# Vector-engine order inside the tile step: activation rounding, next-tile block maximum and second half of the gated product

A Trainium2 kernel in raw Bass, reviewed for correctness before it was run.

## The reference

~~~python
import numpy as np
import jax
import jax.numpy as jnp
def _softmax(x, axis=-1):
    return jax.nn.softmax(x, axis=axis)
def _gelu(x):
    return jax.nn.gelu(x, approximate=True)
def _silu(x):
    return jax.nn.silu(x)
def _sigmoid(x):
    return jax.nn.sigmoid(x)
def _layernorm(x, axis=-1, eps=1e-05):
    m = jnp.mean(x, axis=axis, keepdims=True)
    v = jnp.var(x, axis=axis, keepdims=True)
    return (x - m) / jnp.sqrt(v + eps)
def _scatter_add(tgt, idx, src, axis=0):
    return tgt.at[idx].add(src)
def _segment_sum(src, seg, n):
    return jax.ops.segment_sum(src, seg, n)
kernel_name = 'mk_prb_d1_jaxref_r4_01b6f6'
def setup_inputs(seed: int=0):
    np.random.seed(seed)
    _w = jnp.asarray
    def _L0_attn_setup():
        import jax, jax.numpy as jnp
        import numpy as np
        import math
        HIDDEN = 256
        HEADS = 8
        HEAD = HIDDEN // HEADS
        B, S = (2, 512)
        SCALE_BASE = 128
        EPS = 1e-05
        def _xpos(x, downscale=False):
            d = x.shape[-1]
            s = x.shape[-2]
            half = d // 2
            scale_vec = (jnp.arange(0, d, 2, dtype=jnp.float32) + 0.4 * d) / (1.4 * d)
            pos = jnp.arange(s, dtype=jnp.float32)
            scale = scale_vec[None, :] ** (pos[:, None] / SCALE_BASE)
            inv_freq = 1.0 / 10000.0 ** (jnp.arange(half, dtype=jnp.float32) / half)
            ang = pos[:, None] * inv_freq[None, :]
            sin, cos = (jnp.sin(ang), jnp.cos(ang))
            if downscale:
                scale = 1.0 / scale
            sinp = jnp.repeat(sin * scale, 2, axis=-1)
            cosp = jnp.repeat(cos * scale, 2, axis=-1)
            x1, x2 = (x[..., ::2], x[..., 1::2])
            rot = jnp.stack([-x2, x1], axis=-1).reshape(x.shape)
            return x * cosp + rot * sinp
        def _gammas(h):
            return 1.0 - jnp.exp(jnp.linspace(math.log(1.0 / 32), math.log(1.0 / 128), h)).astype(jnp.float32)
        key = jax.random.key(seed)
        ks = jax.random.split(key, 6)
        X = jax.random.normal(ks[0], (B, S, HIDDEN), dtype=jnp.float32)
        W_Q = jax.random.normal(ks[1], (HEADS, HIDDEN, HEAD), dtype=jnp.float32) / HIDDEN
        W_K = jax.random.normal(ks[2], (HEADS, HIDDEN, HEAD), dtype=jnp.float32) / HIDDEN
        W_V = jax.random.normal(ks[3], (HEADS, HIDDEN, HEAD), dtype=jnp.float32) / HIDDEN
        W_G = jax.random.normal(ks[4], (HIDDEN, HIDDEN), dtype=jnp.float32) / HIDDEN
        W_O = jax.random.normal(ks[5], (HIDDEN, HIDDEN), dtype=jnp.float32) / HIDDEN
        gn_weight = jnp.ones((HIDDEN,), dtype=jnp.float32)
        gn_bias = jnp.zeros((HIDDEN,), dtype=jnp.float32)
        return dict(X=X, W_Q=W_Q, W_K=W_K, W_V=W_V, W_G=W_G, W_O=W_O, gn_weight=gn_weight, gn_bias=gn_bias)
    _L0_attn_in = _L0_attn_setup()
    def _L0_ffn_setup():
        import jax, jax.numpy as jnp
        import numpy as np
        BLOCK = 16
        _GRID = jnp.array([0.0, 0.5, 1.0, 1.5, 2.0, 3.0, 4.0, 6.0], dtype=jnp.float32)
        _MID = jnp.array([0.25, 0.75, 1.25, 1.75, 2.5, 3.5, 5.0], dtype=jnp.float32)
        def fp4_quant_dequant(x):
            shape = x.shape
            xb = x.reshape(shape[:-1] + (shape[-1] // BLOCK, BLOCK))
            scale = jnp.max(jnp.abs(xb), axis=-1, keepdims=True) / 6.0
            scale = jnp.maximum(scale, jnp.float32(1e-12))
            xn = xb / scale
            idx = jnp.searchsorted(_MID, jnp.abs(xn))
            q = _GRID[idx] * jnp.sign(xn) * scale
            return q.reshape(shape)
        def fp4_linear(x, w):
            xq = fp4_quant_dequant(x)
            wq = fp4_quant_dequant(w)
            return jnp.einsum('bsk,nk->bsn', xq, wq)
        key = jax.random.key(seed)
        k1, k2, k3, k4 = jax.random.split(key, 4)
        H, I = (256, 704)
        x = jax.random.normal(k1, (4, 1024, H), dtype=jnp.float32)
        w_gate = jax.random.normal(k2, (I, H), dtype=jnp.float32) * 0.02
        w_up = jax.random.normal(k3, (I, H), dtype=jnp.float32) * 0.02
        w_down = jax.random.normal(k4, (H, I), dtype=jnp.float32) * 0.02
        return {'x': x, 'w_gate': w_gate, 'w_up': w_up, 'w_down': w_down}
    _L0_ffn_in = _L0_ffn_setup()
    _d = {'L0_attn_X': _L0_attn_in['X'], 'L0_attn_W_Q': _L0_attn_in['W_Q'], 'L0_attn_W_K': _L0_attn_in['W_K'], 'L0_attn_W_V': _L0_attn_in['W_V'], 'L0_attn_W_G': _L0_attn_in['W_G'], 'L0_attn_W_O': _L0_attn_in['W_O'], 'L0_attn_gn_weight': _L0_attn_in['gn_weight'], 'L0_attn_gn_bias': _L0_attn_in['gn_bias'], 'L0_ffn_w_gate': _L0_ffn_in['w_gate'], 'L0_ffn_w_up': _L0_ffn_in['w_up'], 'L0_ffn_w_down': _L0_ffn_in['w_down']}
    _x0 = _d['L0_attn_X']
    _d['L0_attn_X'] = jax.random.normal(jax.random.fold_in(jax.random.key(seed), 1), (8, 1024, 256), dtype=_x0.dtype)
    del _x0
    return _d
def reference(L0_attn_X, L0_attn_W_Q, L0_attn_W_K, L0_attn_W_V, L0_attn_W_G, L0_attn_W_O, L0_attn_gn_weight, L0_attn_gn_bias, L0_ffn_w_gate, L0_ffn_w_up, L0_ffn_w_down):
    def _L0_attn_ref(X, W_Q, W_K, W_V, W_G, W_O, gn_weight, gn_bias):
        import jax, jax.numpy as jnp
        import numpy as np
        import math
        HIDDEN = 256
        HEADS = 8
        HEAD = HIDDEN // HEADS
        B, S = (2, 512)
        SCALE_BASE = 128
        EPS = 1e-05
        def _xpos(x, downscale=False):
            d = x.shape[-1]
            s = x.shape[-2]
            half = d // 2
            scale_vec = (jnp.arange(0, d, 2, dtype=jnp.float32) + 0.4 * d) / (1.4 * d)
            pos = jnp.arange(s, dtype=jnp.float32)
            scale = scale_vec[None, :] ** (pos[:, None] / SCALE_BASE)
            inv_freq = 1.0 / 10000.0 ** (jnp.arange(half, dtype=jnp.float32) / half)
            ang = pos[:, None] * inv_freq[None, :]
            sin, cos = (jnp.sin(ang), jnp.cos(ang))
            if downscale:
                scale = 1.0 / scale
            sinp = jnp.repeat(sin * scale, 2, axis=-1)
            cosp = jnp.repeat(cos * scale, 2, axis=-1)
            x1, x2 = (x[..., ::2], x[..., 1::2])
            rot = jnp.stack([-x2, x1], axis=-1).reshape(x.shape)
            return x * cosp + rot * sinp
        def _gammas(h):
            return 1.0 - jnp.exp(jnp.linspace(math.log(1.0 / 32), math.log(1.0 / 128), h)).astype(jnp.float32)
        b, s, _ = X.shape
        h, _, dv = W_V.shape
        Q = _xpos(jnp.einsum('bse,hed->bhsd', X, W_Q))
        K = _xpos(jnp.einsum('bse,hed->bhsd', X, W_K), downscale=True)
        V = jnp.einsum('bse,hed->bhsd', X, W_V)
        gam = _gammas(h)
        n = jnp.arange(s)
        diff = n[:, None] - n[None, :]
        mask = diff >= 0
        D = jnp.where(mask[None], gam[:, None, None] ** jnp.where(mask, diff, 0)[None].astype(jnp.float32), 0.0)
        scores = jnp.einsum('bhsd,bhtd->bhst', Q, K) * D[None]
        Y = jnp.einsum('bhst,bhtv->bhsv', scores, V)
        Y = jnp.transpose(Y, (0, 2, 1, 3))
        mu = Y.mean(-1, keepdims=True)
        var = Y.var(-1, keepdims=True)
        Yn = ((Y - mu) / jnp.sqrt(var + EPS)).reshape(b, s, h * dv) * gn_weight + gn_bias
        gate = X @ W_G
        gate = gate * jax.nn.sigmoid(gate)
        return gate * Yn @ W_O
    def _L0_ffn_ref(x, w_gate, w_up, w_down):
        import jax, jax.numpy as jnp
        import numpy as np
        BLOCK = 16
        _GRID = jnp.array([0.0, 0.5, 1.0, 1.5, 2.0, 3.0, 4.0, 6.0], dtype=jnp.float32)
        _MID = jnp.array([0.25, 0.75, 1.25, 1.75, 2.5, 3.5, 5.0], dtype=jnp.float32)
        def fp4_quant_dequant(x):
            shape = x.shape
            xb = x.reshape(shape[:-1] + (shape[-1] // BLOCK, BLOCK))
            scale = jnp.max(jnp.abs(xb), axis=-1, keepdims=True) / 6.0
            scale = jnp.maximum(scale, jnp.float32(1e-12))
            xn = xb / scale
            idx = jnp.searchsorted(_MID, jnp.abs(xn))
            q = _GRID[idx] * jnp.sign(xn) * scale
            return q.reshape(shape)
        def fp4_linear(x, w):
            xq = fp4_quant_dequant(x)
            wq = fp4_quant_dequant(w)
            return jnp.einsum('bsk,nk->bsn', xq, wq)
        gate = fp4_linear(x, w_gate)
        y = fp4_linear(x, w_up)
        h = jax.nn.silu(gate) * y
        return fp4_linear(h, w_down)
    x = L0_attn_X
    xn = _layernorm(x, axis=-1)
    x = x + _L0_attn_ref(xn, L0_attn_W_Q, L0_attn_W_K, L0_attn_W_V, L0_attn_W_G, L0_attn_W_O, L0_attn_gn_weight, L0_attn_gn_bias) + _L0_ffn_ref(xn, L0_ffn_w_gate, L0_ffn_w_up, L0_ffn_w_down)
    return x
_drawn_inputs = setup_inputs
def setup_inputs(seed=0):
    import zlib
    import numpy as np
    out = dict(_drawn_inputs(seed))
    spreads = {'L0_attn_gn_weight': (1.0, 0.6), 'L0_attn_gn_bias': (0.0, 0.8)}
    factors = {'L0_attn_W_Q': 8.0,
     'L0_attn_W_K': 8.0,
     'L0_attn_W_V': 8.0,
     'L0_attn_W_G': 8.0,
     'L0_attn_W_O': 8.0}
    for name, (base, spread) in spreads.items():
        noise = np.random.default_rng([zlib.crc32(name.encode()), seed]).standard_normal(out[name].shape)
        drawn = base * np.exp(spread * noise) if base else spread * noise
        out[name] = jnp.asarray(drawn.astype(out[name].dtype))
    for name, factor in factors.items():
        out[name] = (out[name] * factor).astype(out[name].dtype)
    return out
~~~

## The kernel before

This version passed the check below.

Parts that the change does not touch are left out, as marked.

~~~python
import math
from contextlib import ExitStack
import numpy as np
import concourse.bass as bass
from concourse import mybir
F32 = mybir.dt.float32
F16 = mybir.dt.float16
BF16 = mybir.dt.bfloat16
F32R = mybir.dt.float32r
ALU = mybir.AluOpType
ACT = mybir.ActivationFunctionType
AX_X = mybir.AxisListType.X
P = 128
B, S, D = 8, 1024, 256
H, HD = 8, 32
G = 2
HG = H // G
F = 704
FH = F // 2
CHUNKS = S // P
TILES = B * CHUNKS
KD = D // P
KF = -(-F // P)
FL = F - (KF - 1) * P
NW = 2 * F // P
BLOCK = 16
SLOTS = 8
EPS = 1e-5
SCALE_BASE = 128
GROW = 2.0**22 * 16 / 15
LEAST = 2.0**22 * (1 + 2.0**-7)
DOWN = 1 - 2.0**-23
def tables():
# ... lines 34 to 46 left out
    causal = np.tile((np.arange(P)[None, :] >= np.arange(P)[:, None])[:, None, :], (1, G, 1))
    return dict(cos=by_chunk(cos), sin=by_chunk(sin), causal=causal.reshape(P, G * P), ident=np.eye(P))
def block_kernel(nc, x, w_q, w_k, w_v, w_g, w_o, gn_w, gn_b, w_gate, w_up, w_down, cos_d, sin_d,
# ... lines 50 to 52 left out
    with ExitStack() as ctx:
        def sb(name, shape, dt=F32):
            return ctx.enter_context(nc.sbuf_tensor(name, shape, dt))
        def sem(name):
            return ctx.enter_context(nc.semaphore(name))
# ... lines 58 to 83 left out
        NBW = (NW * D + KD * F) // BLOCK
# ... lines 85 to 91 left out
        x_shift = sb("x_shift", [P, 1])
        xn = sb("xn", [P, 2, D])
        x_max = sb("x_max", [P, D // BLOCK])
        x_scale = sb("x_scale", [P, D // BLOCK])
        x_inv = sb("x_inv", [P, D // BLOCK])
# ... lines 97 to 117 left out
        zT = sb("zT", [P, KD, P])
        silu = sb("silu", [P, 2, FH])
        h = sb("h", [P, F])
        h_max = sb("h_max", [P, F // BLOCK])
# ... lines 122 to 131 left out
        bank0 = ctx.enter_context(nc.psum_tensor("bank0", [P, 512], F32))
        bank1 = ctx.enter_context(nc.psum_tensor("bank1", [P, 512], F32))
        quad = ctx.enter_context(nc.psum_tensor("quad", [P, HG, 512], F32))
        bank6 = ctx.enter_context(nc.psum_tensor("bank6", [P, 512], F32))
        bank7 = ctx.enter_context(nc.psum_tensor("bank7", [P, 512], F32))
# ... lines 137 to 139 left out
        b_gate = [bank[2], bank[4]]
        b_up = [bank[3], bank[5]]
        b_hT = [bank[2], bank[3]]
        b_out = bank[4]
# ... lines 144 to 166 left out
        x_shifted = stage("x_shifted")
        x_scaled = stage("x_scaled", 4)
        x_round = stage("x_round", 3)
        xT_low = stage("xT_low")
# ... lines 171 to 174 left out
        z_mul = stage("z_mul")
        h_mul = stage("h_mul", 2)
        h_scaled = stage("h_scaled", 4)
        h_round = stage("h_round", 3)
# ... lines 179 to 183 left out
        h_divided = stage("h_divided")
        x_normed = stage("x_normed")
        x_abs = stage("x_abs")
        xT_high = stage("xT_high")
# ... lines 188 to 193 left out
        affine = stage("affine", KD)
        silus = stage("silus", 2)
        h_abs = stage("h_abs")
        hT_high = stage("hT_high", 2)
# ... lines 198 to 212 left out
        def step_upto(name, i):
            return upto(name, i + 2)
        def exists(n):
            return 0 <= n < TILES
        def blocks(ap):
            return ap.rearrange("p (b k) -> p b k", k=BLOCK)
        def heads(ap):
# ... lines 220 to 241 left out
        def _(sp):
# ... lines 243 to 251 left out
            def step(i):
                if exists(i - 1):
                    sp.wait_ge(summed, upto("summed", i - 1))
                    if i >= 2:
                        sp.wait_ge(stored, upto("stored", i - 2))
                    sp.dma_start(out_t[(i - 1) * P:i * P, :], y_out[:, (i - 1) % 2, :]).then_inc(stored, 16)
                if i + AHEAD < TILES:
                    load(i + AHEAD)
            tile, rest = divmod(F, P)
            load(0)
            sp.dma_start(raw_gu[:, 0:4, :], tiles_of(w_gate, 0, 4 * P)).then_inc(w_landed[0], 16)
            sp.dma_start(raw_gu[:, 4:tile, :], tiles_of(w_gate, 4 * P, tile * P)).then_inc(w_landed[1], 16)
            sp.dma_start(raw_gu[0:rest, tile, :], w_gate[tile * P:F, :]).then_inc(w_landed[1], 16)
            sp.dma_start(raw_gu[rest:P, tile, :], w_up[0:P - rest, :]).then_inc(w_landed[1], 16)
            sp.dma_start(raw_gu[:, tile + 1:8, :], tiles_of(w_up, P - rest, 8 * P - F)).then_inc(w_landed[1], 16)
            load(1)
            sp.dma_start(raw_gu[:, 8:NW, :], tiles_of(w_up, 8 * P - F, F)).then_inc(w_landed[2], 16)
            load(2)
            for r in range(KD):
                sp.dma_start(raw[:, NW * D + r * F:NW * D + (r + 1) * F],
                             w_down[r * P:(r + 1) * P, :]).then_inc(w_landed[GU_PARTS + r], 16)
            for n in range(3, AHEAD):
                load(n)
            for i in range(TILES + 1):
                step(i)
            sp.wait_ge(stored, upto("stored", TILES - 1))
        @block.gpsimd
        def _(pool):
            pool.memset(power[:], -0.5).then_inc(cleared, 1)
            pool.memset(moments[:], 1.0).then_inc(cleared, 1)
            pool.memset(state[:], 0.0).then_inc(cleared, 1)
            pool.wait_ge(cleared, 3)
            def step(i):
                pool.wait_ge(var_ready, step_upto("var_ready", i))
                if exists(i + 1):
                    pool.wait_ge(x_normed, upto("x_normed", i + 1))
                pool.tensor_tensor(rstd[:], var_eps[:], power[:], ALU.pow).then_inc(rstd_ready, 1)
                if exists(i):
                    pool.wait_ge(rope, upto("rope", i))
                    pool.tensor_tensor(qk[:], qk_cos[:], qk_sin[:], ALU.add).then_inc(rope_add, 1)
                    pool.wait_ge(h_scaled, upto("h_scaled", i))
                    pool.tensor_tensor(blocks(h_quot[:]), blocks(h[:]), spread(h_inv[:]),
                                       ALU.mult).then_inc(h_divided, 1)
                if exists(i + 2):
                    pool.wait_ge(x_scaled, upto("x_scaled", i + 2))
                    pool.tensor_tensor(blocks(x_quot[:]), blocks(xn[:, i % 2, :]), spread(x_inv[:]),
                                       ALU.mult).then_inc(x_divided, 1)
            def divide(n):
                cols, scales = PARTS[n], slice(PARTS[n].start // BLOCK, PARTS[n].stop // BLOCK)
                pool.wait_ge(w_scaled[n], 4)
                pool.tensor_tensor(blocks(raw[:, cols]), blocks(raw[:, cols]), spread(w_inv[:, scales]),
                                   ALU.mult).then_inc(w_divided, 1)
            def round_off(n):
                cols, at = PARTS[n], slice(PARTS[n].start // BLOCK, PARTS[n].stop // BLOCK)
                pool.wait_ge(w_abs, n + 1)
                pool.tensor_scalar(w_magic[:, cols], w_magic[:, cols], LEAST, None, ALU.max).then_inc(w_rounded[n], 1)
                pool.wait_ge(w_rounded[n], 1)
                pool.tensor_tensor(raw[:, cols], raw[:, cols], w_magic[:, cols], ALU.add).then_inc(w_rounded[n], 1)
                pool.wait_ge(w_rounded[n], 2)
                pool.tensor_tensor(w_grid[:, cols], raw[:, cols], w_magic[:, cols],
                                   ALU.subtract).then_inc(w_rounded[n], 1)
                pool.wait_ge(w_rounded[n], 3)
                pool.tensor_tensor(blocks(raw[:, cols]), blocks(w_grid[:, cols]), spread(w_scale[:, at]),
                                   ALU.mult).then_inc(w_rounded[n], 1)
            step(-2)
            divide(0)
            step(-1)
            divide(1)
            divide(2)
            pool.wait_ge(qkvg_high, 1)
            pool.tensor_tensor(w_qkvg_lo[:], w_qkvg[:], w_qkvg_hi[:].bitcast(F32), ALU.subtract).then_inc(qkvg_low, 1)
            divide(3)
            divide(4)
            round_off(3)
            for i in range(TILES + 1):
                step(i)
        @block.vector
        def _(dve):
            def bounds(n):
                return PARTS[n], slice(PARTS[n].start // BLOCK, PARTS[n].stop // BLOCK)
            def scale(*parts):
                for n in parts:
                    cols, at = bounds(n)
                    dve.wait_ge(w_landed[n], 16 * PART_LOADS[n])
                    dve.tensor_reduce(w_inv[:, at], blocks(raw[:, cols]), AX_X, ALU.max,
                                      apply_absolute_value=True).then_inc(w_scaled[n], 1)
                for n in parts:
                    cols, at = bounds(n)
                    dve.wait_ge(w_scaled[n], 1)
                    dve.tensor_scalar(w_scale[:, at], w_inv[:, at], 1.0 / 6.0, 1e-12,
                                      ALU.mult, ALU.max).then_inc(w_scaled[n], 1)
                for n in parts:
                    cols, at = bounds(n)
                    dve.wait_ge(w_scaled[n], 2)
                    dve.reciprocal(w_inv[:, at], w_scale[:, at]).then_inc(w_scaled[n], 1)
                for n in parts:
                    cols, at = bounds(n)
                    dve.wait_ge(w_scaled[n], 3)
                    dve.tensor_scalar(w_inv[:, at], w_inv[:, at], DOWN, None, ALU.mult).then_inc(w_scaled[n], 1)
            def round_off(*parts):
                for n in parts:
                    cols, at = bounds(n)
                    dve.wait_ge(w_abs, n + 1)
                    dve.scalar_tensor_tensor(raw[:, cols], w_magic[:, cols], LEAST, raw[:, cols],
                                             ALU.max, ALU.subtract).then_inc(w_rounded[n], 2)
                for n in parts:
                    cols, at = bounds(n)
                    dve.wait_ge(w_rounded[n], 2)
                    dve.scalar_tensor_tensor(w_grid[:, cols], w_magic[:, cols], LEAST, raw[:, cols],
                                             ALU.max, ALU.subtract).then_inc(w_rounded[n], 1)
                for n in parts:
                    cols, at = bounds(n)
                    dve.wait_ge(w_rounded[n], 3)
                    dve.tensor_tensor(blocks(raw[:, cols]), blocks(w_grid[:, cols]), spread(w_scale[:, at]),
                                      ALU.mult).then_inc(w_rounded[n], 1)
            def low_parts(n):
                for k, (hi, lo, src) in enumerate(weight_groups(n)):
                    dve.wait_ge(w_high, sum(PART_GROUPS[:n]) + k + 1)
                    dve.tensor_tensor(lo, src, hi.bitcast(F32), ALU.subtract).then_inc(w_low, 1)
            def centre_values():
                dve.wait_ge(c_landed, 16 * CONSTS)
                w_val = lambda k: heads(w_qkvg[:, k, 2 * D:3 * D])
                for k in range(KD):
                    dve.tensor_reduce(v_total[:, k * H:(k + 1) * H], w_val(k), AX_X, ALU.add).then_inc(v_centred, 1)
                for k in range(KD):
                    dve.wait_ge(v_centred, k + 1)
                    dve.scalar_tensor_tensor(w_val(k), spread(v_total[:, k * H:(k + 1) * H], HD), -1.0 / HD, w_val(k),
                                             ALU.mult, ALU.add).then_inc(v_centred, 1)
            def step(i):
                here, last, ahead = exists(i), exists(i - 1), exists(i + 2)
                u = i % CHUNKS
                if ahead:
                    dve.wait_ge(x_stats, upto("x_stats", i + 2, 1))
                    if i == -2:
                        dve.wait_ge(cleared, 3)
                    dve.bn_aggr(moments[:, 0:2], stats[:]).then_inc(x_stats, 1)
                if last:
                    dve.wait_ge(squared, upto("squared", i - 1))
                    dve.tensor_reduce(moments[:, 2:], heads(y_sq[:]), AX_X, ALU.add).then_inc(y_sum, 1)
                if i >= -2:
                    if ahead:
                        dve.wait_ge(x_stats, upto("x_stats", i + 2))
                    if last:
                        dve.wait_ge(y_sum, upto("y_sum", i - 1))
                    dve.tensor_scalar(var_eps[:], moments[:, 1:], EPS, None, ALU.add).then_inc(var_ready, 1)
                if last:
                    dve.wait_ge(h_round, upto("h_round", i - 1, 2))
                    if i >= 2:
                        dve.wait_ge(h_turned, upto("h_turned", i - 2))
                    dve.tensor_tensor(blocks(hq[:]), blocks(h_grid[:]), spread(h_scale[:]),
                                      ALU.mult).then_inc(h_round, 1)
                if here:
                    dve.wait_ge(qk_ready, upto("qk_ready", i))
                    if i == 0:
                        dve.wait_ge(tables_landed, 16 * 2)
                    if i >= 1:
                        dve.wait_ge(rope_add, upto("rope_add", i - 1))
                    dve.tensor_tensor(pairs(qk_cos[:]), pairs(b_qk), spread(cos[:, u, :], 2), ALU.mult).then_inc(rope, 1)
                    dve.tensor_tensor(pairs(qk_sin[:]), pairs(b_qk)[:, :, ::-1], pairs(sin[:, u, :]),
                                      ALU.mult).then_inc(rope, 1)
                if exists(i + 3):
                    dve.wait_ge(loaded, upto("loaded", i + 3))
                    dve.bn_stats(stats[:], x_in[:, (i + 3) % SLOTS, :]).then_inc(x_stats, 1)
                if ahead:
                    dve.wait_ge(rstd_ready, step_upto("rstd_ready", i))
                    dve.scalar_tensor_tensor(x_shift[:], moments[:, 0:1], -1.0, rstd[:, 0:1],
                                             ALU.mult, ALU.mult).then_inc(x_shifted, 1)
                if here:
                    dve.wait_ge(silus, upto("silus", i, 1))
                    if i >= 1:
                        dve.wait_ge(h_divided, upto("h_divided", i - 1))
                    dve.tensor_tensor(h[:, 0:FH], silu[:, 0, :], b_up[0][:, 0:FH], ALU.mult).then_inc(h_mul, 1)
                if last:
                    dve.wait_ge(rstd_ready, step_upto("rstd_ready", i))
                    if i >= 2:
                        dve.wait_ge(z_turned, upto("z_turned", i - 2))
                    dve.tensor_tensor(heads(y_hat[:]), heads(b_y[:, 0:D]), spread(rstd[:, 1:], HD),
                                      ALU.mult).then_inc(y_normed, 1)
                if exists(i + 1):
                    dve.wait_ge(x_abs, upto("x_abs", i + 1))
                    dve.scalar_tensor_tensor(x_diff[:], x_magic[:], LEAST, x_quot[:],
                                             ALU.max, ALU.subtract).then_inc(x_round, 1)
                    dve.wait_ge(x_round, upto("x_round", i + 1, 1))
                    dve.scalar_tensor_tensor(x_grid[:], x_magic[:], LEAST, x_diff[:],
                                             ALU.max, ALU.subtract).then_inc(x_round, 1)
                    dve.wait_ge(x_round, upto("x_round", i + 1, 2))
                    if i >= 0:
                        dve.wait_ge(x_turned, upto("x_turned", i))
                    dve.tensor_tensor(blocks(xq[:]), blocks(x_grid[:]), spread(x_scale[:]),
                                      ALU.mult).then_inc(x_round, 1)
                if ahead:
                    dve.wait_ge(x_normed, upto("x_normed", i + 2))
                    dve.tensor_reduce(x_max[:], blocks(xn[:, i % 2, :]), AX_X, ALU.max,
                                      apply_absolute_value=True).then_inc(x_scaled, 1)
                if here:
                    dve.wait_ge(silus, upto("silus", i, 2))
                    dve.tensor_tensor(h[:, FH:F], silu[:, 1, :], b_up[1][:, 0:FH], ALU.mult).then_inc(h_mul, 1)
                if here:
                    dve.wait_ge(h_mul, upto("h_mul", i))
                    dve.tensor_reduce(h_max[:], blocks(h[:]), AX_X, ALU.max,
                                      apply_absolute_value=True).then_inc(h_scaled, 1)
                if ahead:
                    dve.wait_ge(x_scaled, upto("x_scaled", i + 2, 1))
                    dve.tensor_scalar(x_scale[:], x_max[:], 1.0 / 6.0, 1e-12, ALU.mult, ALU.max).then_inc(x_scaled, 1)
                if here:
                    dve.wait_ge(s_ready, upto("s_ready", i))
                    if i == 0:
                        dve.wait_ge(c_landed, 16 * CONSTS)
                    if i >= 1:
                        dve.wait_ge(yT_ready, upto("yT_ready", i - 1))
                    mask = causal[:].unsqueeze(1).broadcast_to([P, 2, G * P])
                    dve.tensor_tensor(probs[:, 0:2, :], quad[:, 0:2, 0:G * P], mask, ALU.mult).then_inc(masked, 1)
                    dve.wait_ge(h_scaled, upto("h_scaled", i, 1))
                    dve.tensor_scalar(h_scale[:], h_max[:], 1.0 / 6.0, 1e-12, ALU.mult, ALU.max).then_inc(h_scaled, 1)
                    dve.tensor_tensor(probs[:, 2:4, :], quad[:, 2:4, 0:G * P], mask, ALU.mult).then_inc(masked, 1)
                    dve.wait_ge(h_scaled, upto("h_scaled", i, 2))
                    dve.reciprocal(h_max[:], h_scale[:]).then_inc(h_scaled, 1)
                if ahead:
                    dve.wait_ge(x_scaled, upto("x_scaled", i + 2, 2))
                    dve.reciprocal(x_max[:], x_scale[:]).then_inc(x_scaled, 1)
                if here:
                    dve.wait_ge(h_scaled, upto("h_scaled", i, 3))
                    dve.tensor_scalar(h_inv[:], h_max[:], DOWN, None, ALU.mult).then_inc(h_scaled, 1)
                if ahead:
                    dve.wait_ge(x_scaled, upto("x_scaled", i + 2, 3))
                    dve.tensor_scalar(x_inv[:], x_max[:], DOWN, None, ALU.mult).then_inc(x_scaled, 1)
                if exists(i + 1):
                    dve.wait_ge(xT_high, upto("xT_high", i + 1))
                    dve.tensor_tensor(xT_lo[:], tiles(b_xT), xT_hi[:].bitcast(F32), ALU.subtract).then_inc(xT_low, 1)
                if last:
                    for part in range(2):
                        ks = slice(part * (KF // 2), (part + 1) * (KF // 2))
                        dve.wait_ge(hT_high, upto("hT_high", i - 1, part + 1))
                        dve.tensor_tensor(hT_lo[:, ks, :], tiles(b_hT[part][:, 0:KF // 2 * P]),
                                          hT_hi[:, ks, :].bitcast(F32), ALU.subtract).then_inc(hT_low, 1)
                if here and u < CHUNKS - 1:
                    dve.wait_ge(kv_ready, state_upto("kv_ready", i))
                    if i >= 1:
                        dve.wait_ge(state_copy, state_upto("state_copy", i - 1))
                    if u == 0:
                        dve.tensor_copy(state_sum[:], b_kv[:, 0:G * HD]).then_inc(kv_add, 1)
                    else:
                        dve.tensor_tensor(state_sum[:], state_sum[:], b_kv[:, 0:G * HD], ALU.add).then_inc(kv_add, 1)
                if last:
                    dve.wait_ge(affine, upto("affine", i - 1))
                    if i >= 2:
                        dve.wait_ge(out_ready, upto("out_ready", i - 2))
                    dve.tensor_tensor(zT[:], u_T[:], tiles(b_zT[:, D:2 * D]), ALU.mult).then_inc(z_mul, 1)
                if here:
                    dve.wait_ge(h_abs, upto("h_abs", i))
                    dve.scalar_tensor_tensor(h_diff[:], h_magic[:], LEAST, h_quot[:],
                                             ALU.max, ALU.subtract).then_inc(h_round, 1)
                    dve.wait_ge(h_round, upto("h_round", i, 1))
                    dve.scalar_tensor_tensor(h_grid[:], h_magic[:], LEAST, h_diff[:],
                                             ALU.max, ALU.subtract).then_inc(h_round, 1)
                if last:
                    dve.wait_ge(out_ready, upto("out_ready", i - 1))
                    if i >= 3:
                        dve.wait_ge(stored, upto("stored", i - 3))
                    dve.tensor_tensor(y_out[:, (i - 1) % 2, :], b_out[:, 0:D], x_in[:, (i - 1) % SLOTS, :],
                                      ALU.add).then_inc(summed, 1)
            scale(0)
            step(-3)
            step(-2)
            scale(1)
            step(-1)
            scale(2, 3)
            round_off(0)
            scale(4)
            centre_values()
            round_off(1)
            low_parts(0)
            round_off(2, 4)
            for n in range(1, len(PARTS)):
                low_parts(n)
            for i in range(TILES + 1):
                step(i)
        @block.scalar
        def _(act):
            def step(i):
                here, last, ahead = exists(i), exists(i - 1), exists(i + 2)
                if last:
                    act.wait_ge(y_ready, upto("y_ready", i - 1))
                    if i >= 2:
                        act.wait_ge(y_sum, upto("y_sum", i - 2))
                    act.activation(y_sq[:], b_y[:, 0:D], ACT.Square, scale=HD ** -0.5).then_inc(squared, 1)
                if here:
                    act.wait_ge(gu_ready, upto("gu_ready", i, 1))
                    if i >= 1:
                        act.wait_ge(h_mul, upto("h_mul", i - 1, 1))
                    act.activation(silu[:, 0, :], b_gate[0][:, 0:FH], ACT.Silu).then_inc(silus, 1)
                if ahead:
                    act.wait_ge(x_shifted, upto("x_shifted", i + 2))
                    if i >= 0:
                        act.wait_ge(x_turned, upto("x_turned", i))
                    act.activation(xn[:, i % 2, :], x_in[:, (i + 2) % SLOTS, :], ACT.Identity,
                                   bias=x_shift[:], scale=rstd[:, 0:1]).then_inc(x_normed, 1)
                if here:
                    act.wait_ge(gu_ready, upto("gu_ready", i, 2))
                    if i >= 1:
                        act.wait_ge(h_mul, upto("h_mul", i - 1, 2))
                    act.activation(silu[:, 1, :], b_gate[1][:, 0:FH], ACT.Silu).then_inc(silus, 1)
                    act.wait_ge(qk_turned, upto("qk_turned", i))
                    if i >= 1:
                        act.wait_ge(yT_ready, upto("yT_ready", i - 1))
                    act.activation(kT[:], tiles(b_qkT[:, D:2 * D]), ACT.Copy).then_inc(qk_copy, 1)
                    act.activation(qT[:], tiles(b_qkT[:, 0:D]), ACT.Copy).then_inc(qk_copy, 1)
                    act.wait_ge(vg_ready, upto("vg_ready", i))
                    act.activation(val[:], b_vg[:, 0:D], ACT.Copy).then_inc(v_copy, 1)
                    if i >= 2:
                        act.wait_ge(z_turned, upto("z_turned", i - 2))
                    act.activation(gate[:, i % 2, :], b_vg[:, D:2 * D], ACT.Silu).then_inc(gate_silu, 1)
                if exists(i + 1):
                    act.wait_ge(x_turned, upto("x_turned", i + 1))
                    if i >= 0:
                        act.wait_ge(vg_ready, upto("vg_ready", i))
                    act.activation(xT_hi[:], tiles(b_xT), ACT.Copy).then_inc(xT_high, 1)
                if last:
                    if i >= 2:
                        act.wait_ge(out_ready, upto("out_ready", i - 2))
                    for part in range(2):
                        ks = slice(part * (KF // 2), (part + 1) * (KF // 2))
                        act.wait_ge(h_turned, upto("h_turned", i - 1, part + 1))
                        act.activation(hT_hi[:, ks, :], tiles(b_hT[part][:, 0:KF // 2 * P]),
                                       ACT.Copy).then_inc(hT_high, 1)
                if last:
                    act.wait_ge(z_turned, upto("z_turned", i - 1))
                    if i >= 2:
                        act.wait_ge(z_mul, upto("z_mul", i - 2))
                    for k in range(KD):
                        act.activation(u_T[:, k, :], b_zT[:, k * P:(k + 1) * P], ACT.Identity,
                                       bias=gnb[:, k:k + 1], scale=gnw[:, k:k + 1]).then_inc(affine, 1)
                if here:
                    act.wait_ge(yT_ready, upto("yT_ready", i))
                    if i >= 1:
                        act.wait_ge(y_ready, upto("y_ready", i - 1))
                    act.activation(yT[:], b_yT[:, 0:D], ACT.Copy).then_inc(yT_copy, 1)
                if here:
                    act.wait_ge(h_divided, upto("h_divided", i))
                    if i >= 1:
                        act.wait_ge(h_round, upto("h_round", i - 1, 2))
                    act.activation(h_magic[:], h_quot[:], ACT.Abs, scale=GROW).then_inc(h_abs, 1)
                if ahead:
                    act.wait_ge(x_divided, upto("x_divided", i + 2))
                    if i >= -1:
                        act.wait_ge(x_round, upto("x_round", i + 1, 2))
                    act.activation(x_magic[:], x_quot[:], ACT.Abs, scale=GROW).then_inc(x_abs, 1)
                if here and i % CHUNKS < CHUNKS - 1:
                    act.wait_ge(kv_add, state_upto("kv_add", i))
                    if i == 0:
                        act.wait_ge(cleared, 3)
                    for r in range(HG):
                        rows = slice(r * HD, (r + 1) * HD)
                        act.activation(tiles(state[:])[rows, :, rows], heads(state_sum[:])[rows],
                                       ACT.Copy).then_inc(state_copy, 1)
            def magnitude(n):
                act.wait_ge(w_divided, n + 1)
                act.activation(w_magic[:, PARTS[n]], raw[:, PARTS[n]], ACT.Abs, scale=GROW).then_inc(w_abs, 1)
            def high_parts(n):
                for k, (hi, lo, src) in enumerate(weight_groups(n)):
                    act.wait_ge(w_turned, sum(PART_GROUPS[:n]) + k + 1)
                    act.activation(hi, src, ACT.Copy).then_inc(w_high, 1)
            act.dma_start(ident[:], ident_d).then_inc(ident_landed, 16)
            for c, src in enumerate((w_q, w_k, w_v)):
                for k in range(KD):
                    act.dma_start(heads(w_qkvg[:, k, c * D:(c + 1) * D]),
                                  src[:, k * P:(k + 1) * P, :].rearrange("h p d -> p h d")).then_inc(c_landed, 16)
            step(-2)
            for dst, src in (
                (w_qkvg[:, :, 3 * D:4 * D], w_g.rearrange("(k p) d -> p k d", p=P)),
                (causal[:], causal_d),
                (w_out[:], w_o.rearrange("(k p) d -> p k d", p=P)),
                *((dst[:, k:k + 1], src[k * P:(k + 1) * P].rearrange("(p a) -> p a", a=1))
                  for dst, src in ((gnw, gn_w), (gnb, gn_b)) for k in range(KD)),
            ):
                act.dma_start(dst, src).then_inc(c_landed, 16)
            act.dma_start(cos[:], cos_d).then_inc(tables_landed, 16)
# ... lines 629 to 643 left out
        def _(pe):
# ... lines 645 to 648 left out
            def step(i):
                here, last = exists(i), exists(i - 1)
                u = i % CHUNKS
                lows = [slice(0, P)] * (KF - 1) + [slice(P - FL, P)]
                if here:
                    pe.wait_ge(xT_high, upto("xT_high", i))
                    pe.wait_ge(xT_low, upto("xT_low", i))
# ... lines 656 to 661 left out
                    for half in range(2):
                        if i == 0 and half == 1:
                            pe.wait_ge(w_low, sum(PART_GROUPS[:-1]))
                        if half == 1 and i >= 2:
                            pe.wait_ge(summed, upto("summed", i - 2))
                        for dst, c in ((b_gate[half], half * FH), (b_up[half], F + half * FH)):
                            for k in range(KD):
                                ins = product(dst[:, 0:FH], xT_hi[:, KD:], xT_lo[:, KD:], w_gu_hi[:, :, c:c + FH],
                                              w_gu_lo[:, :, c:c + FH], k, start=k == 0, stop=k == KD - 1)
                        ins.then_inc(gu_ready, 1)
                    if i == 0:
# ... lines 673 to 680 left out
                    ins.then_inc(vg_ready, 1)
                if here:
                    pe.wait_ge(qk_copy, upto("qk_copy", i))
                    pe.wait_ge(h_mul, upto("h_mul", i))
                    for g in range(G):
                        for r in range(HG):
                            rows = slice(r * HD, (r + 1) * HD)
                            ins = pe.matmul(quad[:, r, g * P:(g + 1) * P], kT[rows, g, :], qT[rows, g, :],
                                            start=True, stop=True)
                    ins.then_inc(s_ready, 1)
                if exists(i + 1):
                    pe.wait_ge(x_round, upto("x_round", i + 1))
                    for j in range(2 * KD):
                        src = xn[:, (i + 1) % 2, :] if j < KD else xq[:]
                        ins = pe.transpose(b_xT[:, j * P:(j + 1) * P], src[:, (j % KD) * P:(j % KD + 1) * P], ident[:])
                    ins.then_inc(x_turned, 1)
                if here and u < CHUNKS - 1:
                    pe.wait_ge(v_copy, upto("v_copy", i))
                    for g in range(G):
                        for r in range(HG):
                            rows, head = slice(r * HD, (r + 1) * HD), (g * HG + r) * HD
                            ins = pe.matmul(b_kv[rows, g * HD:(g + 1) * HD], qk[:, D + head:D + head + HD],
                                            val[:, head:head + HD], start=True, stop=True)
                    ins.then_inc(kv_ready, 1)
                if last:
                    pe.wait_ge(h_round, upto("h_round", i - 1))
                    if here:
                        pe.wait_ge(masked, upto("masked", i, 1))
                    for part in range(2):
# ... lines 710 to 713 left out
                    pe.wait_ge(y_normed, upto("y_normed", i - 1))
                    if here:
                        pe.wait_ge(masked, upto("masked", i))
                    for j in range(2 * KD):
                        src = y_hat[:] if j < KD else gate[:, (i - 1) % 2, :]
                        ins = pe.transpose(b_zT[:, j * P:(j + 1) * P], src[:, (j % KD) * P:(j % KD + 1) * P], ident[:])
                    ins.then_inc(z_turned, 1)
                if here:
                    pe.wait_ge(masked, upto("masked", i))
                    pe.wait_ge(v_copy, upto("v_copy", i))
# ... lines 724 to 726 left out
                    for g in range(G):
                        cols = slice(g * P, (g + 1) * P)
                        if u > 0:
                            pe.matmul(b_yT[:, cols], state[:, cols], qT[:, g, :], start=True, stop=False)
                        for r in range(HG):
                            rows, head = slice(r * HD, (r + 1) * HD), (g * HG + r) * HD
                            ins = pe.matmul(b_yT[rows, cols], val[:, head:head + HD],
                                            probs[:, r, cols], start=u == 0, stop=True)
                    ins.then_inc(yT_ready, 1)
                if last:
# ... lines 737 to 748 left out
                    ins.then_inc(out_ready, 1)
                if here:
                    pe.wait_ge(yT_copy, upto("yT_copy", i))
                    for g in range(G):
# ... lines 753 to 781 left out
AHEAD = 5
CONSTS = 3 * KD + 3 + 2 * KD
GU_PARTS = -(-NW // 4)
PARTS = ([slice(4 * n * D, min(4 * (n + 1), NW) * D) for n in range(GU_PARTS)]
         + [slice(NW * D + r * F, NW * D + (r + 1) * F) for r in range(KD)])
PART_LOADS = [1, 4, 1, 1, 1]
PART_GROUPS = [2] * len(PARTS)
_INS = ["L0_attn_X", "L0_attn_W_Q", "L0_attn_W_K", "L0_attn_W_V", "L0_attn_W_G", "L0_attn_W_O",
        "L0_attn_gn_weight", "L0_attn_gn_bias", "L0_ffn_w_gate", "L0_ffn_w_up", "L0_ffn_w_down"]
def kernel(**inputs):
# ... lines 792 to 801 left out
    for name, a in arrays.items():
        args.append(nc.dram_tensor(name, a.shape, _mybir.dt.from_np(a.dtype), kind="ExternalInput").ap())
    args.append(nc.dram_tensor("out_0_dram", (B, S, D), _mybir.dt.float32, kind="ExternalOutput").ap())
# ... lines 805 to 808 left out
~~~

## The change

The rounding of tile i+1 on the vector engine is three dependent instructions (`x_diff`, `x_grid`, `xq`), each waiting for the one before it. The change places independent work in the two gaps: the block maximum of tile i+2 after `x_diff`, and the second half of `h` after `x_grid`. The engine then has something to run while each result drains, and `h_mul`, which the tensor engine needs before the scores, arrives earlier. The arithmetic, buffers and increments per step stay the same.

~~~diff
--- before.py
+++ after.py
@@ -430,23 +430,25 @@
                 if exists(i + 1):
                     dve.wait_ge(x_abs, upto("x_abs", i + 1))
                     dve.scalar_tensor_tensor(x_diff[:], x_magic[:], LEAST, x_quot[:],
                                              ALU.max, ALU.subtract).then_inc(x_round, 1)
+                if ahead:
+                    dve.wait_ge(x_normed, upto("x_normed", i + 2))
+                    dve.tensor_reduce(x_max[:], blocks(xn[:, i % 2, :]), AX_X, ALU.max,
+                                      apply_absolute_value=True).then_inc(x_scaled, 1)
+                if exists(i + 1):
                     dve.wait_ge(x_round, upto("x_round", i + 1, 1))
                     dve.scalar_tensor_tensor(x_grid[:], x_magic[:], LEAST, x_diff[:],
                                              ALU.max, ALU.subtract).then_inc(x_round, 1)
+                if here:
+                    dve.wait_ge(silus, upto("silus", i, 2))
+                    dve.tensor_tensor(h[:, FH:F], silu[:, 1, :], b_up[1][:, 0:FH], ALU.mult).then_inc(h_mul, 1)
+                if exists(i + 1):
                     dve.wait_ge(x_round, upto("x_round", i + 1, 2))
                     if i >= 0:
                         dve.wait_ge(x_turned, upto("x_turned", i))
                     dve.tensor_tensor(blocks(xq[:]), blocks(x_grid[:]), spread(x_scale[:]),
                                       ALU.mult).then_inc(x_round, 1)
-                if ahead:
-                    dve.wait_ge(x_normed, upto("x_normed", i + 2))
-                    dve.tensor_reduce(x_max[:], blocks(xn[:, i % 2, :]), AX_X, ALU.max,
-                                      apply_absolute_value=True).then_inc(x_scaled, 1)
-                if here:
-                    dve.wait_ge(silus, upto("silus", i, 2))
-                    dve.tensor_tensor(h[:, FH:F], silu[:, 1, :], b_up[1][:, 0:FH], ALU.mult).then_inc(h_mul, 1)
                 if here:
                     dve.wait_ge(h_mul, upto("h_mul", i))
                     dve.tensor_reduce(h_max[:], blocks(h[:]), AX_X, ALU.max,
                                       apply_absolute_value=True).then_inc(h_scaled, 1)
~~~

## The check

The check is the build for the chip, then a run in the instruction-level simulator with its race detector on. The run must end, and the outputs must be finite and agree with the reference within bounds. The ways it can end:

A. it passes
B. a data race: two accesses to the same memory (SBUF, PSUM or DRAM) that nothing orders, a PSUM bank conflict among them
C. a semaphore race: a wait that different increments can meet, or an increment or clear that is not ordered with a wait and can change what the wait sees
D. deadlock or hang: instructions wait on each other for ever, whether the build finds the cycle, the simulator stops, or the run times out
E. NaN or inf turns up in an output or on the way
F. wrong values: finite, but they differ from the reference by more than the check allows
G. a read of memory that was never written or still holds another tile's data, or an access out of bounds
H. the build refuses the kernel: no space, an operand or instruction that the hardware rules do not allow, or a check of the builder such as low-precision accumulation
I. the chip stops the program with an error

## The review, before the run

Only the vector queue's order changes. The old order was `x_diff`, `x_grid`, `xq`, `x_max`, `h` second half. The new order is `x_diff`, `x_max`, `x_grid`, `h` second half, `xq`. The risk lies in waits that have moved ahead of signals, and in orderings that the old sequence gave for free.

**Deadlock.**
- `x_max` now waits for `x_normed(i+2)` before `x_grid(i+1)` is issued. ACT reaches that activation after `y_ready(i-1)`, `gu_ready(i,1)`, `x_shifted(i+2)` and `x_turned(i)`. PE issues `x_turned(i)` in step i-1, and vector issues `x_shifted(i+2)` earlier in step i. None needs `x_grid(i+1)` or `xq(i+1)`.
- The second `h` product now waits for `silus(i,2)` before `xq(i+1)`. It needs `gu_ready(i,2)`, which comes before PE's `wait_ge(x_round, upto("x_round", i + 1))`. Half 1 waits for `summed(i-2)`, issued in vector step i-1, and at i=0 for `w_low`, finished before the main loop.
- In step(-1), `x_normed(1)` precedes ACT's wait for `x_turned(0)` within the same step, so there is no cycle. In step(-2) only the reduction runs. At i=TILES none of the moved blocks runs.

**Counts.** `x_scaled` still gets 4 per tile, `x_round` 3 and `h_mul` 2, all from vector, with the order within each semaphore unchanged. `x_max` is still the first `x_scaled` increment. Pool's wait for the full tile i+1 count is over before `x_max(i+2)` can increment, because `x_abs(i+1)` follows `x_divided(i+1)`.

**Buffers.**
- `x_max`: the earlier overwrite must follow `x_inv(i+1)`'s read. `wait_ge(x_abs, upto("x_abs", i + 1))` still precedes it, and that chain passes through Pool's wait for all four `x_scaled`. Safe.
- `x_quot`: read by `x_diff(i+1)`. Pool overwrites it after the full `x_scaled(i+2)`, and vector has waited for `x_round(i+1,1)` by then. Safe.
- `x_magic`: ACT's overwrite waits for `x_round(i+1,2)` explicitly. Safe.
- `xn`: the slot i%2 is written after `x_turned(i)`. PE's `x_turned(i+1)` reads the other slot. Safe.
- `h`: the first-half product in the same step waited for `h_divided(i-1)`. The `h_max` reduction still waits for both `h_mul`. Safe.
- PSUM: `b_up[1]` is read after `silus(i,2)`, and PE reuses `quad` only after `h_mul(i)`. Safe.
- `xq`: still waits for `x_turned(i)`, and PE waits for all three `x_round`. Safe.

**Least trusted place: `x_scale`.** `xq(i+1)` reads `spread(x_scale[:])`, and the later `tensor_scalar(x_scale[:], x_max[:], ...)` overwrites it for tile i+2. That write waits for `x_scaled(i+2,1)`, incremented by `x_max`.

Formerly `x_max` followed `xq`, so in-order completion made the wait cover `xq` too. Now `x_max` precedes `xq`. The `h_max` wait on `h_mul(i)` also names instructions before `xq`. At i=-1 the reader and the writer are adjacent, and no semaphore says that the read is over.

What remains is program order on one engine, for a write after a read. The Trainium skill's VectorE page says that a following operation does not start until the pipe empties. The same-engine hazard it measured is a read after a write. An in-order engine reads the old scale before a later instruction writes the new one, so the values are right.

A detector that demands a completion signal for same-engine write-after-read would report it. The old code does not settle the matter: `h_scale` has the same read-then-write pattern, but its `h_scaled(i,1)` increment still follows `hq`. Waiting for the full `x_round(i+1)` before the `x_scale` write would remove the doubt.

**Numerics, shapes, initialisation.** Operands, dtypes and slices are identical, and every first read still follows its first write.

Chances: A 60%, B 34%, C 1%, D 2%, E 0.5%, F 1%, G 0.5%, H 0.5%, I 0.5%.

Forecast: A.

## The result

The version failed with a data race.

~~~text
RaceCondition: Single-core race (core 0)
WRITE(x_scale) without proper synchronization with prior op READ(x_scale) which is DVE instruction #25, but this WRITE is only synchronized with DVE instructions through #24.
Prior Instruction I-1095 : DVE TensorTensor wait:S[x_round]>=2 out=[dt.float32@xq_set:[[256, 128], [1, 256]]] in=[dt.float16@x_grid_set:[[256, 128], [1, 256]], dt.float32@x_scale_set:[[16, 128], [1, 16], [0, 16]]] op=AluOpType.mult  update:S[x_round]++1
Current Instruction I-1097 : DVE TensorScalarPtr wait:S[x_scaled]>=5 out=[dt.float32@x_scale_set:[[16, 128], [1, 16]]] in=[dt.float32@x_max_set:[[16, 128], [1, 16]], 0.16666666666666666, 0.000000000001] op0=AluOpType.mult reverse0=False op1=AluOpType.max reverse1=False apply_transpose=False is_tensor_scalar_addr=False is_scalar_tensor_tensor=False is_tensor_tensor_scan=False negate_second_output=False  update:S[x_scaled]++1
~~~

## The repair

A later version passed the same check. Against the failing version:

~~~diff
--- before.py
+++ after.py
@@ -448,18 +448,20 @@
                         dve.wait_ge(x_turned, upto("x_turned", i))
                     dve.tensor_tensor(blocks(xq[:]), blocks(x_grid[:]), spread(x_scale[:]),
                                       ALU.mult).then_inc(x_round, 1)
                 if here:
                     dve.wait_ge(h_mul, upto("h_mul", i))
                     dve.tensor_reduce(h_max[:], blocks(h[:]), AX_X, ALU.max,
                                       apply_absolute_value=True).then_inc(h_scaled, 1)
                 if ahead:
                     dve.wait_ge(x_scaled, upto("x_scaled", i + 2, 1))
+                    if i >= -1:
+                        dve.wait_ge(x_round, upto("x_round", i + 1))
                     dve.tensor_scalar(x_scale[:], x_max[:], 1.0 / 6.0, 1e-12, ALU.mult, ALU.max).then_inc(x_scaled, 1)
                 if here:
                     dve.wait_ge(s_ready, upto("s_ready", i))
                     if i == 0:
                         dve.wait_ge(c_landed, 16 * CONSTS)
                     if i >= 1:
                         dve.wait_ge(yT_ready, upto("yT_ready", i - 1))
                     mask = causal[:].unsqueeze(1).broadcast_to([P, 2, G * P])
                     dve.tensor_tensor(probs[:, 0:2, :], quad[:, 0:2, 0:G * P], mask, ALU.mult).then_inc(masked, 1)
~~~

## Why

**The fault.** `x_scale` is one `[P, D // BLOCK]` tile, used again for every activation tile. Two of the instructions that use it in one vector step matter here. The rounding of tile i+1 reads it in `dve.tensor_tensor(blocks(xq[:]), blocks(x_grid[:]), spread(x_scale[:]),`. Later in the same queue, `dve.tensor_scalar(x_scale[:], x_max[:], 1.0 / 6.0, 1e-12, ALU.mult, ALU.max)` overwrites it for tile i+2. This is a write after a read on one engine. The only wait directly before the write is `dve.wait_ge(x_scaled, upto("x_scaled", i + 2, 1))`, which the `x_max` reduction meets.

Before the change, `x_max` stood after `xq`. A wait for its completion therefore covered the earlier `xq` as well. The change moved `x_max` to before `x_grid` and `xq`. The wait still protects the read of `x_max`, but it no longer says anything about `xq`.

**The trip.** The message has `wait:S[x_scaled]>=5`. With four increments per tile, 5 is the first increment of tile 1, so i + 2 = 1 and i = -1. The reader's `wait:S[x_round]>=2` is the second increment of tile 0, so i + 1 = 0, which agrees.

Counting vector instructions without waits gives the same place:

- `scale(0)` is 1 to 4.
- `step(-3)` is 5 (`bn_stats`).
- `step(-2)` is 6 to 13.
- `scale(1)` is 14 to 17.
- `step(-1)` has `bn_aggr` 18, `var_eps` 19, `bn_stats` 20, `x_shift` 21, `x_diff` 22, `x_max` 23, `x_grid` 24, `xq` 25, and the `x_scale` write 26.

The message names the read as #25 and the ordering as reaching #24. The `x_scaled` wait reaches only #23. The #24 comes from the wait in front of `xq` itself, which needed `x_grid`. Nothing names #25.

**Later steps.** By the code, the same gap stands in every step from 0 on where `ahead` holds. There `h_max` comes between, waiting for `h_mul(i)`. The second `h` product used to follow `xq`, so that wait covered it. The change moved this product before `xq` too, so the cover is gone. The run stopped at `step(-1)`, so these steps were not run.

**The repair.** The active line is `dve.wait_ge(x_round, upto("x_round", i + 1))`, placed before the `x_scale` write. `x_round` gets three increments per tile and `xq` makes the third, so the wait names the missing reader. The guard `if i >= -1:` leaves out `step(-2)`, which has no `xq`. The wait cannot hang, because `xq` is earlier in the same queue.

This is a cure and does not merely silence the check: the write is held until the read has completed. Nothing else changed, so the new order of `x_max`, `x_grid` and the `h` product stayed as it was, and the version passed. That clears the other moved waits as far as this check can see.

The evidence does not settle whether the failing version would have given right values. The run ended before any output was compared.

## On a chip

Harm on a chip is not shown. The Trainium skill's page "VectorE: DVE Perf Modes" measured stale data without a semaphore only for a same-engine read after a write; it draws the next operation as starting after the last input is consumed, which would leave this read unharmed, but it adds that an instruction that is not held starts earlier. No measurement of a write after a read on one engine is shown.

## The review in hindsight

The review found the pair, the buffer and the mechanism: "Now `x_max` precedes `xq`", the `h_mul` wait that names only instructions before `xq`, and i=-1 as the bare case. It even proposed the wait that the repair added. It then chose A and left B at 34%.

The step that went wrong is "An in-order engine reads the old scale before a later instruction writes the new one, so the values are right." That answers a question about values. The check also runs a race detector, and the review, though it named the doubt, forecast without grounds that program order on one engine would satisfy it.

Its support was also too strong. It took from the VectorE page that a following operation does not start until the pipe empties, but that page adds an exception for operations that are not held.

The review was fair that the old code holds no pair that settles the rule, since `h_scale` stayed covered by `h_scaled(i,1)`. That could have been read the other way: the `x_scale` and `h_scale` overwrites in the passing version were both covered by a completion wait, and this change removed the cover from one of them.

## What to carry to other kernels

When an instruction that increments a semaphore moves earlier in its queue, list everything it has jumped over, because each later wait on that increment stops covering those instructions. For every small tile used again on one engine, find the completion wait between the last read and the next write; here the race detector did not accept program order on the vector engine in its place. Check the prologue trips separately, since instructions that give accidental cover in the steady loop may be absent there.
